# A change to a kernel

A Trainium2 kernel in raw Bass. Each change is traced through the code before it is run; then its result is given, and at the end why.

## The inputs

From the reference program:

~~~python
kernel_name = 'mk_macaron_d4_jaxref_r8_7e680e'
~~~

The reference program's inputs, by name, type and shape:

~~~text
L0_attn_x: float32 [4, 1024, 128]
L0_attn_Wq: float32 [128, 128]
L0_attn_Wk: float32 [128, 128]
L0_attn_Wv: float32 [128, 128]
L0_attn_Wfc: float32 [128, 128]
L0_ffn_router_w: float32 [8, 128]
L0_ffn_w1: float32 [8, 512, 128]
L0_ffn_b1: float32 [8, 512]
L0_ffn_w2: float32 [8, 128, 512]
L0_ffn_b2: float32 [8, 128]
L1_attn_w_qkv: float32 [128, 384]
L1_attn_w_out: float32 [128, 128]
L1_attn_b_out: float32 [128]
L1_ffn_w_gate: int32 [384, 128]
L1_ffn_w_up: int32 [384, 128]
L1_ffn_w_down: int32 [128, 384]
L2_attn_Wq: float32 [128, 128]
L2_attn_bq: float32 [128]
L2_attn_Wk: float32 [128, 128]
L2_attn_bk: float32 [128]
L2_attn_Wv: float32 [128, 128]
L2_attn_bv: float32 [128]
L2_attn_gamma: float32 []
L2_ffn_router_w: float32 [128, 8]
L2_ffn_router_b: float32 [8]
L2_ffn_w1: float32 [8, 128, 512]
L2_ffn_b1: float32 [8, 512]
L2_ffn_w2: float32 [8, 512, 128]
L2_ffn_b2: float32 [8, 128]
L3_attn_time_maa_x: float32 [128]
L3_attn_time_maa_w: float32 [128]
L3_attn_time_maa_k: float32 [128]
L3_attn_time_maa_v: float32 [128]
L3_attn_time_maa_r: float32 [128]
L3_attn_time_maa_g: float32 [128]
L3_attn_time_maa_w1: float32 [128, 160]
L3_attn_time_maa_w2: float32 [5, 32, 128]
L3_attn_time_decay: float32 [128]
L3_attn_time_decay_w1: float32 [128, 64]
L3_attn_time_decay_w2: float32 [64, 128]
L3_attn_time_faaaa: float32 [16, 8]
L3_attn_W_r: float32 [128, 128]
L3_attn_W_k: float32 [128, 128]
L3_attn_W_v: float32 [128, 128]
L3_attn_W_g: float32 [128, 128]
L3_attn_W_o: float32 [128, 128]
L3_attn_ln_gamma: float32 [128]
L3_attn_ln_beta: float32 [128]
L3_ffn_W_r: float32 [128, 128]
L3_ffn_W_k: float32 [128, 128]
L3_ffn_W_v: float32 [128, 128]
L3_ffn_mu_r: float32 [128]
L3_ffn_mu_k: float32 [128]
~~~

## The kernel

This version passes the check below. Parts that the changes do not touch are left out, as marked.

~~~python
from contextlib import ExitStack
import numpy as np
import concourse.bass as bass
import concourse.mybir as mybir
F32 = mybir.dt.float32
BF16 = mybir.dt.bfloat16
I32 = mybir.dt.int32
U32 = mybir.dt.uint32
ALU = mybir.AluOpType
ACT = mybir.ActivationFunctionType
AX = mybir.AxisListType
P = 128
B, S, D = 4, 1024, 128
T = B * S
CH = 512
TPC = CH // P
NCH = T // CH
# ... lines 18 to 23 left out
TOPK = 2
# ... lines 25 to 35 left out
def need(eng, sem, count):
    if isinstance(count, int) and count <= 0:
        return
    eng.wait_ge(sem, count)
# ... lines 40 to 43 left out
class Chain:
    def __init__(self, eng, sem, start):
        self.eng, self.sem, self.count = eng, sem, start
# ... lines 47 to 49 left out
    def wait(self):
        need(self.eng, self.sem, self.count)
# ... lines 52 to 69 left out
def open_net(nc, st, ins):
    n = Net()
    n.ins = ins
    def sb(name, shape, dt=F32):
        return st.enter_context(nc.sbuf_tensor(name, shape, dt))
    n.x = sb("x", [P, T])
    n.xnT = [sb("xnT0", [P, T]), sb("xnT1", [P, T])]
    n.pos = sb("pos", [P, NTT * TOPK], U32)
# ... lines 78 to 95 left out
    n.banks = st.enter_context(nc.psum_tensor("bank", [P, 8, 512], F32))
    n.bank = [n.banks[:, i, :] for i in range(8)]
# ... lines 98 to 112 left out
class Norm:
    def __init__(self, nc, st, net, tag, dest, route, across=False, settled=False, joint=False, deep=False, by_act=False):
        self.across, self.settled, self.joint = across, settled, joint
        def sb(name, shape, dt=F32):
            return st.enter_context(nc.sbuf_tensor(f"{tag}_norm_{name}", shape, dt))
        def sem(name):
            return st.sem(f"{tag}_norm_{name}")
        self.nc, self.net, self.dest, self.route = nc, net, dest, route
# ... lines 121 to 139 left out
        self.tbank, self.rbank = net.bank[6], net.bank[7]
        self.var_ready, self.rstd_ready, self.xn_ready = sem("var_ready"), sem("rstd_ready"), sem("xn_ready")
        self.turned, self.kept, self.x_whole = sem("turned"), sem("kept"), sem("x_whole")
# ... lines 143 to 213 left out
    def spread(self, act, c):
        nc = self.nc
        act.wait_ge(self.shift_ready, c + 1)
        if self.route:
            need(act, self.turned, c - XRING + 1)
            need(act, self.scattered[c % XRING], 16 * TPC * TOPK * (c // XRING))
        elif not self.settled:
            need(act, self.turned, c - self.depth + 1)
# ... lines 222 to 226 left out
    def spread_tile(self, act, c, i):
        if i == 0:
            act.wait_ge(self.shift_ready, c + 1)
            need(act, self.turned, c - self.depth + 1)
# ... lines 231 to 236 left out
    def pick(self, dve, c, bias):
# ... lines 238 to 264 left out
        nc.vector.tensor_tensor(self.gap[:], self.m2[:], self.m1[:], ALU.subtract).then_inc(self.gap_ready, 1)
# ... lines 266 to 282 left out
    def place(self, dve, c):
        nc = self.nc
        own = Chain(dve, self.own_route, c * 23 + 17)
        pos = self.view(self.net.pos, c, TOPK)
# ... lines 287 to 302 left out
        nc.vector.tensor_scalar(pos, self.row_of[:], 1.0, None, ALU.mult).then_inc(self.placed, 1)
    def table(self, dve):
        nc, net = self.nc, self.net
# ... lines 306 to 317 left out
        for half in (0, E):
            step.then(nc.vector.tensor_tensor(self.dcnt[:, half:half + E - 1], self.cnt[:, 1:E], self.cnt[:, 0:E - 1], ALU.subtract))
        step.then(nc.vector.tensor_tensor(self.dcnt[:, E - 1:E], self.cnt[:, 0:1], self.cnt[:, E - 1:E], ALU.subtract))
# ... lines 321 to 348 left out
        step.then(nc.vector.tensor_tensor(self.sl[:], self.sr[:], self.sc[:], ALU.subtract))
# ... lines 350 to 354 left out
        step.then(nc.vector.tensor_tensor(net.slot_row[:], self.sr[:], net.slot_skip[:], ALU.subtract))
# ... lines 356 to 399 left out
    def scatter(self, pool, c, tiles=range(TPC)):
        pool.wait_ge(self.placed, c + 1)
        pool.wait_ge(self.doubled, 2 * (c + 1))
        for i in tiles:
            for k in range(TOPK):
                n = self.tile_at(c, i) * TOPK + k
                self.nc.gpsimd.indirect_dma_start(
                    out=self.net.xs_rows, out_offset=bass.IndirectOffsetOnAxis(ap=self.net.pos[:, n:n + 1], axis=0),
# ... lines 408 to 411 left out
    def turn(self, pe, c):
        pe.wait_ge(self.xn_ready, c + 1)
        if not self.settled:
            need(pe, self.kept, c)
        xn = self.turned_rows(c)
        for i in range(TPC):
            s = slice(i * P, (i + 1) * P)
            ins = self.nc.tensor.transpose(self.tbank[:, s], xn[:, i, :], self.net.ident[:])
        ins.then_inc(self.turned, 1)
# ... lines 421 to 428 left out
        nc, net = self.nc, self.net
# ... lines 430 to 448 left out
    def keep(self, act, c, spread=True):
        if spread:
            self.spread(act, c)
        act.wait_ge(self.turned, c + 1)
        if self.route:
            need(act, self.logits_ready, c)
            self.nc.scalar.activation(self.xs[:], self.tbank[:], ACT.Copy).then_inc(self.kept, 1)
            rows = self.xn[:, c % XRING]
            self.nc.scalar.activation(rows[:, 1, :, 0:D], rows[:, 0, :, 0:D], ACT.Copy).then_inc(self.doubled, 1)
            self.nc.scalar.activation(rows[:, :, :, D], self.view(self.net.back_row, c, TOPK).rearrange("p t k -> p k t"),
                                      ACT.Copy).then_inc(self.doubled, 1)
        else:
            self.nc.scalar.activation(self.view(self.dest, c), self.tbank[:].rearrange("p (t d) -> p t d", d=D),
                                      ACT.Copy).then_inc(self.kept, 1)
# ... lines 463 to 469 left out
    def all_pe(self, pe, c, rw=None):
        self.turn(pe, c)
# ... lines 472 to 503 left out
def load_stage(nc, net, router):
    ins = net.ins
    with Scope(nc) as st:
# ... lines 507 to 510 left out
        set_up, zeros_set, cleared = st.sem("constants_set"), st.sem("zeros_set"), st.sem("rows_cleared")
# ... lines 512 to 560 left out
        def _(pool):
# ... lines 562 to 564 left out
            nc.gpsimd.memset(net.euler[:], float(np.e)).then_inc(set_up, 1)
# ... lines 566 to 570 left out
        def _(pe):
            pe.wait_ge(first_loaded, 16 * len(first))
            pe.wait_ge(set_up, 1)
            def body(c, depth):
# ... lines 575 to 577 left out
                norm.turn(pe, c)
# ... lines 579 to 605 left out
def moe_stage(nc, net, tag, layer, func, front=None):
    with Scope(nc) as st:
        norm = front.norm if front else None
        part = Part(nc, st, tag)
# ... lines 610 to 618 left out
        w_kept, turned, xT_kept, hid_ready, hb_ready, hs_ready, y_ready, y_kept, row_step, bias_gated = (
# ... lines 620 to 622 left out
        hbank, tbank, ybank = net.bank[0:2], net.bank[2:4], net.bank[4:6]
# ... lines 624 to 626 left out
        def slot_values(eng, table, i, largest):
            return nc.values_load_multi_w_load_instructions(
                table[0:1, i:i + GROUP], [eng.engine], min_val=0, max_val=largest,
# ... lines 630 to 646 left out
        def _(pe):
            def turn(i):
                pe.wait_ge(loaded[i % RING], 16 * (i // RING + 1))
                need(pe, xT_kept, i - 1)
                nc.tensor.transpose(tbank[i % 2][:, 0:P], xr[:, i % RING, 0:D], net.ident[:]).then_inc(turned, 1)
# ... lines 652 to 667 left out
            turn(0)
            turn(1)
            for s in range(SLOTS + 2):
                if s < SLOTS:
                    hidden(s)
                if s + 2 < SLOTS:
                    turn(s + 2)
# ... lines 675 to 679 left out
                if norm and s == TURN:
                    norm.turn(pe, 0)
        @block.scalar
        def _(act):
            def prepare(i):
                need(act, hid_ready, i - WRING + 1)
                nc.scalar.activation(wr[:, i % WRING, :], w1[:, bass.ds(first[i % GROUP], FF)], ACT.Copy).then_inc(w_kept, 1)
                act.wait_ge(turned, i + 1)
                nc.scalar.activation(xT[:, i % 3, :], tbank[i % 2][:, 0:P], ACT.Copy).then_inc(xT_kept, 1)
# ... lines 689 to 715 left out
        def _(dve):
# ... lines 717 to 743 left out
            step.then(nc.vector.tensor_tensor(spare[:], net.spare_row, spare[:], ALU.subtract))
# ... lines 745 to 767 left out
H = 16
HD = D // H
class Part:
    def __init__(self, nc, st, tag):
        self.nc, self.st, self.tag = nc, st, tag
    def sb(self, name, shape, dt=F32):
        return self.st.enter_context(self.nc.sbuf_tensor(f"{self.tag}_{name}", shape, dt))
    def sem(self, name):
        return self.st.sem(f"{self.tag}_{name}")
class Returned:
    def __init__(self, nc, st, net, tag, dest, bank, across=False, bufs=3):
        self.nc, self.net, self.BUFS = nc, net, bufs
        part = Part(nc, st, tag + "_in")
        self.norm = Norm(nc, st, net, tag + "_in", dest, False, across=across, deep=bufs > 1)
        self.norm.tbank = bank
# ... lines 783 to 804 left out
    def turns_in(self, bank):
        self.norm.tbank = bank
def head_mix_stage(nc, net, tag, src, dest, router, front):
    with Scope(nc) as st:
        norm = Norm(nc, st, net, tag, dest, True)
        front.turns_in(net.bank[6])
        part = Part(nc, st, tag)
# ... lines 812 to 822 left out
        qkv_bank, s_bank, m_bank, y_bank = net.bank[0:2], net.bank[2:4], net.bank[4:6], net.bank[6]
# ... lines 824 to 840 left out
        def _(pe):
# ... lines 842 to 863 left out
            def turn_mixed(c):
# ... lines 865 to 867 left out
                for i in range(TPC):
                    s = slice(i * P, (i + 1) * P)
                    ins = nc.tensor.transpose(y_bank[:, s], mixed_tiles[:, c % 2, s], net.ident[:])
                ins.then_inc(mix_turned, 1)
            def project(c):
                pe.wait_ge(mixT_kept, c + 1)
                for i in range(TPC):
                    s = slice(i * P, (i + 1) * P)
# ... lines 876 to 878 left out
            for n in range(-3, NTT):
# ... lines 880 to 889 left out
                if after == 2:
                    pe.wait_ge(y_added, c)
                    norm.turn(pe, c - 1)
# ... lines 893 to 897 left out
                if n == -1:
                    front.norm.turn(pe, 1)
                if coming(n, 3):
                    need(pe, norm.kept, c)
                    front.norm.turn(pe, c + 2)
# ... lines 903 to 909 left out
        def _(act):
            def keep(n):
# ... lines 912 to 914 left out
                nc.scalar.activation(kv[:, n % KV, :], qkv_bank[n % 2][:, at:at + 2 * D], ACT.Copy).then_inc(kv_kept, 1)
# ... lines 916 to 923 left out
            def keep_mix(c):
                need(act, y_ready, c)
                act.wait_ge(mix_turned, c + 1)
                nc.scalar.activation(mixT[:], y_bank[:], ACT.Copy).then_inc(mixT_kept, 1)
# ... lines 928 to 991 left out
        def _(dve):
# ... lines 993 to 1003 left out
            def below_top(n):
# ... lines 1005 to 1010 left out
                nc.vector.tensor_tensor(grid(logit[:, n % 2, :], H), s, bcast(grid(top[:, n % 2, :], 1), [P, H, H]),
                                        ALU.subtract).then_inc(logit_ready, 1)
# ... lines 1013 to 1087 left out
def swiglu_stage(nc, net, tag, src, dest, router, preload=(), front=None):
    with Scope(nc) as st:
        norm = Norm(nc, st, net, tag, dest, router is not None, joint=router is not None)
        router = router or Router()
        part = Part(nc, st, tag)
        powers = Powers(nc, net, part) if norm.route else None
        if front:
            front.turns_in(net.bank[5])
# ... lines 1096 to 1112 left out
        def _(pe):
            def gate_up(c, j):
                if front and j == 0:
                    pe.wait_ge(front.kept, c + 1)
                for w, banks in ((net.L1_wg, (0, 1, 0)), (net.L1_wu, (2, 3, 2))):
                    need(pe, h_ready, c * HC + (1 if j == 2 else 0))
                    ins = nc.tensor.matmul(net.bank[banks[j]][:], w[:, j * P:(j + 1) * P],
                                           src[:, bass.ds(c * CH, CH)], start=True, stop=True)
                ins.then_inc(gu_ready, 1)
            def down(c):
                pe.wait_ge(h_ready, (c + 1) * HC)
                need(pe, y_added, c)
                for i in range(TPC):
                    for j in range(HC):
                        ins = nc.tensor.matmul(net.bank[4][:, i * P:(i + 1) * P], hs[:, j, i * P:(i + 1) * P],
                                               net.L1_wd[:, j, :], start=(j == 0), stop=(j == HC - 1))
                ins.then_inc(y_ready, 1)
            def body(c, depth):
# ... lines 1131 to 1134 left out
                if depth > 0:
                    norm.turn(pe, c - 1)
                if front and c == 0:
                    front.norm.turn(pe, 1)
# ... lines 1139 to 1144 left out
                if front and c + 2 < NCH:
                    front.norm.turn(pe, c + 2)
# ... lines 1147 to 1156 left out
        def _(act):
            def silu(c, j):
                need(act, h_ready, c * HC + j - 1)
                act.wait_ge(gu_ready, c * HC + j + 1)
                nc.scalar.activation(sg[:, j % 2, :], net.bank[(0, 1, 0)[j]][:], ACT.Silu).then_inc(silu_ready, 1)
# ... lines 1162 to 1205 left out
        def _(dve):
            def mult(c, j):
                need(dve, y_ready, c)
                dve.wait_ge(silu_ready, c * HC + j + 1)
                nc.vector.tensor_tensor(hs[:, j, :], sg[:, j % 2, :], net.bank[(2, 3, 2)[j]][:],
                                        ALU.mult).then_inc(h_ready, 1)
            def add(c):
                x = net.x[:, bass.ds(c * CH, CH)]
                dve.wait_ge(y_ready, c + 1)
                nc.vector.scalar_tensor_tensor(x, net.bank[4][:], 0.5, x, ALU.mult, ALU.add).then_inc(y_added, 1)
# ... lines 1216 to 1231 left out
                mult(c, 0)
                if gates:
                    norm.pick(dve, c - 2, router.rb)
                    norm.mark(dve, c - 2)
                if coming:
                    front.combine(dve, c + 2)
                mult(c, 1)
                if before and not norm.route:
                    norm.apply(dve, c - 1)
                if coming:
                    front.stats(dve, c + 2)
                mult(c, 2)
                if powers and c == 1:
                    powers.squares(dve)
                    powers.raise_bit(dve, 0)
                if before and norm.route:
                    norm.apply(dve, c - 1)
                if gates:
                    norm.weigh(dve, c - 2, marked=True)
                    norm.place(dve, c - 2)
                if coming:
                    front.norm.apply(dve, c + 2)
                if powers and c > 0:
                    powers.raise_bit(dve, c)
                add(c)
                norm.stats(dve, c)
            def tail(c):
                if norm.route:
                    norm.pick(dve, c - 1, router.rb)
                    norm.mark(dve, c - 1)
                    powers.mask(dve)
                norm.apply(dve, c)
                if norm.route:
                    norm.weigh(dve, c - 1, marked=True)
                    norm.place(dve, c - 1)
                    norm.pick(dve, c, router.rb)
                    norm.weigh(dve, c)
                    norm.place(dve, c)
                    norm.table(dve)
            deep_rounds(body, tail)
HPB = S // CH
TPB = S // P
NPART = 3
Q_RUNS = ((0, 3, 0, 0), (3, 2, 1, 0), (5, 1, 2, 0))
K_RUNS = ((0, 3, 0, 1), (3, 2, 0, 1), (5, 1, 0, 1))
NS = 6
KROWS = NS * HD
GROUP_ROWS = P // 2
QRING = 4
HRING = 2 * QRING
LEAD = 2
MROWS = 3
VCOL = 32
HEADS_SUMMED = 3
SUM_COLS = HEADS_SUMMED * (HD + 1)
def slot(t, h, start, rows):
    at = (h // 2 % 2) * GROUP_ROWS + start
    return t[at:at + rows, (h // 4 * 2 + h % 2) % QRING, :]
NLOADS = len(Q_RUNS) + len(K_RUNS)
def load_head(net, sp, q_parts, k_parts, b, h):
    for parts, t, runs in ((q_parts, net.Q, Q_RUNS), (k_parts, net.K, K_RUNS)):
        for at, count, p, step in runs:
            rows = parts[p:p + (count if step else 1), h * HD:(h + 1) * HD, b * S:(b + 1) * S]
            sp.dma_start(slot(t, h, at * HD, count * HD),
                         rows if step else rows.broadcast_to([count, HD, S])).then_inc(net.heads_loaded[h % HRING], 16)
def rope_stage(nc, net, tag, src, q_parts, k_parts):
    with Scope(nc) as st:
        part = Part(nc, st, tag)
        cos, sin = net.cos, net.sin
        rot = {w: part.sb(f"{w}_cos", [P, CH]) for w in "qk"}
        rot2 = {w: part.sb(f"{w}_sin", [P, CH]) for w in "qk"}
        full = {w: part.sb(f"{w}_full", [P, NPART, CH]) for w in "qk"}
        split = {w: part.sb(f"{w}_parts", [P, 2, NPART, CH], BF16) for w in "qk"}
        set_up, heads_clear, qk_ready, v_ready, turned = (
            part.sem(k) for k in ("set_up", "heads_clear", "qk_ready", "v_ready", "turned"))
        part_in = {w: part.sem(f"{w}_part_in") for w in "qk"}
        part_out = {w: part.sem(f"{w}_part_out") for w in "qk"}
        v_kept = part.sem("v_kept")
        stored = [part.sem(f"parts_stored{hf}") for hf in range(HPB)]
        block = st.block()
# ... lines 1312 to 1328 stand in the diff
            for hf in range(HPB):
                sp.wait_ge(stored[hf], 16 * 2 * NPART * B)
        @block.tensor
        def _(pe):
            def body(c, b, hf):
                xc = src[:, c * CH:(c + 1) * CH]
                for n in range(4):
                    need(pe, turned, 2 * (c - 1) + n // 2 + 1)
                    nc.tensor.matmul(net.bank[n][:], net.L1_wqk[:, n, :], xc, start=True, stop=True).then_inc(qk_ready, 1)
                need(pe, v_kept, c)
                for i in range(TPC):
                    t = slice(i * P, (i + 1) * P)
                    ins = nc.tensor.matmul(net.bank[4][:, t], xc[:, t], net.L1_wv[:], start=True, stop=True)
                ins.then_inc(v_ready, 1)
# ... lines 1343 to 1392 stand in the diff
        norm = Norm(nc, st, net, tag, dest, False)
        part = Part(nc, st, tag)
        RING = 5
        PAIRS = TPB // 2
        AHEAD = H - 2
        NMRING = 3
        SPANS = (3, 3, 3, 3, 2, 2)
        V1 = HD + 1
        UNITS = B * H
        MCOLS = MROWS * TPB
        TURN_AT, GATHER_AT, END_AT = 4, 4, 6
        PV_LAG = 3
        pT = part.sb("pT", [P, RING, S])
        nm = part.sb("nm", [P, NMRING, TPB])
        rem = part.sb("m_rem", [P, 2, TPB])
        mcols = part.sb("m_cols", [P, NMRING, MROWS, TPB], BF16)
        ident16 = part.sb("ident16", [P, P], BF16)
        mparts = part.sb("m_parts", [MCOLS, 2, P], BF16)
        rd = part.sb("rden", [P, 2, TPB, HEADS_SUMMED])
        vb = part.sb("vb", [P, H, TPB, VCOL])
        sums = part.sb("sums", [P, CH])
        pv_sel = part.sb("pv_sel", [P, HPB * SUM_COLS])
        o = part.sb("o", [P, 2, TPB, D])
        oT = part.sb("oT", [P, S])
        loaded = net.heads_loaded
        m_rows = [part.sem(f"m_rows{n}") for n in range(2)]
        experts = part.sem("experts_loaded")
        (sel_loaded, v_clear, v_ready, a_ready, a_used, nm_split, split_step, s_ready, s_used, pv_step, sums_kept,
         over_step, y_added) = (part.sem(k) for k in (
             "sel_loaded", "v_clear", "v_ready", "a_ready", "a_used", "nm_split", "split_step", "s_ready", "s_used",
             "pv_step", "sums_kept", "over_step", "y_added"))
        pv_bank = net.bank[6]
        block = st.block()
        first_of = [sum(SPANS[:g]) for g in range(len(SPANS))]
        def a_bank(n):
            return net.banks[:, 2 * (n % 2):2 * (n % 2) + 2, :]
        def s_bank(n):
            return net.bank[(4, 5, 7)[n % 3]]
        def span(h):
            g = max(g for g in range(len(SPANS)) if first_of[g] <= h)
            return g, h - first_of[g], SPANS[g]
        def opens(h):
            return span(h)[1] == 0
        def closes(h):
            g, at, size = span(h)
            return at == size - 1
        def closed(u):
            if u < 0:
                return 0
            b, h = divmod(u, H)
            return b * len(SPANS) + span(h)[0] + (1 if closes(h) else 0)
        def ahead(b, h):
            if h < H:
                return b, h
            return None if is_last(b, B) else (b + 1, h - H)
        def before(b, h):
            if h > 0:
                return b, h - 1
            return None if is_first(b) else (b - 1, H - 1)
        def chunk(b, hf):
            return b * HPB + hf
        def p_at(b, h, kt):
            return ((b * H + h) * TPB + kt) % RING
        a_place, s_place = {}, {("max", 0, 0): 0}
        for v in range(LEAD):
            for qt in range(TPB):
                a_place["row", *divmod(v, H), qt] = len(a_place)
        for u in range(UNITS):
            b, h = divmod(u, H)
            for kt in range(TPB):
                if u + LEAD < UNITS:
                    a_place["row", *divmod(u + LEAD, H), kt] = len(a_place)
                for hf in range(HPB):
                    s_place["score", b, h, kt, hf] = len(s_place)
                if kt == TURN_AT and u + 1 < UNITS:
                    s_place["max", *divmod(u + 1, H)] = len(s_place)
                if kt == GATHER_AT and u > 0 and closes((u - 1) % H):
                    a_place["sums", *divmod(u - 1, H)] = len(a_place)
                if kt == END_AT and b > 0:
                    if h in (0, 1):
# ... lines 1473 to 1478 left out
        for hf in range(HPB):
            s_place["o", B - 1, hf] = len(s_place)
        for hf in range(HPB):
            a_place["y", B - 1, hf] = len(a_place)
        for hf in range(HPB):
            s_place["xn", B - 1, hf] = len(s_place)
        @block.sync
        def _(sp):
            def rows(b, h):
                sp.wait_ge(s_used, s_place["max", b, h] + 1)
                for n in range(MROWS):
                    dst = slot(net.Q, h, KROWS + n, 1).rearrange("r (a t) -> r a t", t=P)
                    sp.dma_start(dst, mparts[n * TPB:(n + 1) * TPB, h % 2, :]).then_inc(m_rows[h % 2], 16)
            def body(b):
                for h in range(H):
                    rows(b, h)
                    fetched = ahead(b, h + HRING - 1)
                    if fetched:
                        last = before(b, h)
                        if last:
                            sp.wait_ge(s_ready, s_place["score", *last, TPB - 1, HPB - 1] + 1)
# ... lines 1500 to 1511 left out
        def _(pe):
# ... lines 1513 to 1518 left out
            def big(b, h, qt, hf):
# ... lines 1520 to 1523 left out
                ins = nc.tensor.matmul(out[:, hf, :], slot(net.Q, h, 0, KROWS)[:, qt * P:(qt + 1) * P],
                                       slot(net.K, h, 0, KROWS)[:, hf * CH:(hf + 1) * CH], start=True, stop=True)
                if hf == HPB - 1:
                    ins.then_inc(a_ready, 1)
            def turn(b, h):
                v = b * H + h
                out = take_s(s_place["max", b, h])
                pe.wait_ge(nm_split, v + 1)
                nc.tensor.matmul(out[0:MCOLS, 0:P], mcols[:, v % NMRING].rearrange("p n q -> p (n q)"), ident16[:],
                                 start=True, stop=True).then_inc(s_ready, 1)
            def small(b, h, kt, hf):
# ... lines 1535 to 1537 left out
                nc.tensor.matmul(out[:], slot(net.K, h, 0, KROWS + MROWS)[:, kt * P:(kt + 1) * P],
                                 slot(net.Q, h, 0, KROWS + MROWS)[:, hf * CH:(hf + 1) * CH],
                                 start=True, stop=True).then_inc(s_ready, 1)
            def pv(row):
# ... lines 1542 to 1544 left out
                if pair == 0 and half == 0:
                    pe.wait_ge(v_ready, unit + 1)
                    need(pe, sums_kept, closed(unit - 1))
                if half == 0:
                    pe.wait_ge(s_used, s_place["score", b, h, 2 * pair + 1, HPB - 1] + 1)
                cols = slice(half * CH // 2, (half + 1) * CH // 2)
                for odd in range(2):
                    kt = 2 * pair + odd
                    for hf in range(HPB):
                        at = (odd * HPB + hf) * VCOL
# ... lines 1555 to 1560 left out
            def gather(b, h):
# ... lines 1562 to 1566 left out
                W = HPB * SUM_COLS
# ... lines 1568 to 1571 left out
            def turn_o(b, hf):
                out = take_s(s_place["o", b, hf])
                pe.wait_ge(a_used, a_place["sums", b, H - 1] + 1)
                for i in range(TPC):
                    ins = nc.tensor.transpose(out[:, i * P:(i + 1) * P], o[:, b % 2, i * HPB + hf, :], net.ident[:])
                ins.then_inc(s_ready, 1)
            def project(b, hf):
                out = take_a(a_place["y", b, hf])
                pe.wait_ge(s_used, s_place["o", b, hf] + 1)
                for i in range(TPC):
                    t = slice(hf * CH + i * P, hf * CH + (i + 1) * P)
# ... lines 1583 to 1598 left out
            def body(b):
                if is_first(b):
                    for h in range(LEAD):
                        for qt in range(TPB):
                            for hf in range(HPB):
                                big(b, h, qt, hf)
                            if h == 1 and qt == 3:
                                turn(b, 0)
                for h in range(H):
                    fetched, last, turned = ahead(b, h + LEAD), before(b, h), ahead(b, h + 1)
                    for kt in range(TPB):
                        for hf in range(HPB):
# ... lines 1611 to 1613 left out
                        if kt == TURN_AT and turned:
                            turn(*turned)
# ... lines 1616 to 1628 left out
        def _(act):
            def exp(b, h, kt):
                need(act, pv_step, ((b * H + h) * TPB + kt - RING) // 2 + 1)
                for hf in range(HPB):
# ... lines 1633 to 1636 left out
            def keep_max(b, h):
# ... lines 1638 to 1640 left out
                nc.scalar.activation(mparts[:, h % 2, :], s_bank(n)[0:MCOLS, 0:P], ACT.Copy).then_inc(s_used, 1)
            def evacuate(b, h):
# ... lines 1643 to 1647 left out
                nc.scalar.activation(sums[:], pv_bank[:], ACT.Copy).then_inc(sums_kept, 1)
            def keep_o(b, hf):
# ... lines 1650 to 1653 left out
                nc.scalar.activation(oT[:, hf * CH:(hf + 1) * CH], s_bank(n), ACT.Copy).then_inc(s_used, 1)
            def keep_norm(b, hf):
                n = s_place["xn", b, hf]
                act.wait_ge(s_ready, n + 1)
                nc.scalar.activation(norm.view(dest, chunk(b, hf)), s_bank(n).rearrange("p (t d) -> p t d", d=D),
                                     ACT.Copy).then_inc(s_used, 1)
            def spread(b, hf, i):
                c = chunk(b, hf)
                if i == 0:
                    act.wait_ge(norm.shift_ready, c + 1)
                    if c > 0:
                        act.wait_ge(s_ready, s_place["xn", *divmod(c - 1, HPB)] + 1)
# ... lines 1666 to 1677 left out
            def body(b):
                if is_first(b):
                    keep_max(b, 0)
                for h in range(H):
                    last, turned = before(b, h), ahead(b, h + 1)
                    for kt in range(TPB):
                        exp(b, h, kt)
                        if kt == TURN_AT and turned:
                            keep_max(*turned)
# ... lines 1687 to 1696 left out
        def _(pool):
            def split_max(b, h):
# ... lines 1699 to 1704 left out
                for n in range(MROWS - 1):
                    steps.then(nc.gpsimd.tensor_copy(parts[:, n, :], left))
                    steps.wait()
                    steps.then(nc.gpsimd.tensor_tensor(rem[:, n, :], left, parts[:, n, :], ALU.subtract))
# ... lines 1709 to 1711 left out
            def copy_v(b, h):
                need(pool, pv_step, ((b - 1) * H + h + 1) * PAIRS)
                nc.gpsimd.tensor_copy(vb[:, h, :, span(h)[1] * V1:(span(h)[1] + 1) * V1],
                                      net.v1[:, bass.ds(b * TPB, TPB), h * (HD + 1):(h + 1) * (HD + 1)]).then_inc(v_ready, 1)
# ... lines 1716 to 1750 left out
        def _(dve):
# ... lines 1752 to 1758 left out
            def over(b, h):
# ... lines 1760 to 1763 left out
                if g == 0 and b > 1:
                    dve.wait_ge(s_ready, s_place["o", b - 2, HPB - 1] + 1)
                pv = a_bank(n)[:, 0, 0:TPC * HPB * SUM_COLS].rearrange(
# ... lines 1767 to 1811 left out
        self.nc, self.net = nc, net
# ... lines 1813 to 1843 left out
def decay_stage(nc, net, tag, src, dest, router):
    with Scope(nc) as st:
        norm = Norm(nc, st, net, tag, dest, True, across=True, joint=True)
        front = Returned(nc, st, net, tag, src, net.bank[6], across=True)
        part = Part(nc, st, tag)
# ... lines 1849 to 1852 left out
        v1, state = part.sb("v1", [P, 2, B, W1]), part.sb("state", [P, 2, B, W1])
        den, rden, y = part.sb("den", [P, B]), part.sb("rden", [P, B]), part.sb("y", [P, B, D])
        set_up, qk_ready, kv_ready, qk_kept, kv_biased, weighted, a_ready, at_ready = (
            part.sem(k) for k in ("set_up", "qk_ready", "kv_ready", "qk_kept", "kv_biased", "weighted", "a_ready", "at_ready"))
# ... lines 1857 to 1860 left out
        qk_bank, kv_bank, num_bank = net.bank[0:2], net.bank[2:4], net.bank[4:6]
# ... lines 1862 to 1873 left out
        def _(pe):
            def turn_front(n):
                need(pe, norm.kept, n - 3)
                front.norm.turn(pe, n)
            def proj(n):
                pe.wait_ge(front.kept, n + 1)
                need(pe, qk_kept, 2 * n)
                nc.tensor.matmul(qk_bank[0][:], net.L2_wq[:], norm.view(src, n), start=True, stop=True).then_inc(qk_ready, 1)
                nc.tensor.matmul(qk_bank[1][:], net.L2_wkv[:, 0:D], norm.view(src, n), start=True,
                                 stop=True).then_inc(qk_ready, 1)
# ... lines 1884 to 1897 left out
            def update(n):
                pe.wait_ge(weighted, n + 1)
                for b in range(B):
                    ins = nc.tensor.matmul(kv_bank[b // 2][:, (b % 2) * W1:(b % 2 + 1) * W1], kd[:, n % 2, b, :],
                                           v1[:, n % 2, b, :], start=True, stop=True)
                ins.then_inc(state_ready, 1)
            def sums(n):
# ... lines 1905 to 1907 left out
                for b in range(B):
                    out = num_bank[b // 2][:, (b % 2) * W1:(b % 2 + 1) * W1]
                    nc.tensor.matmul(out, aT[:, b, :], v1[:, n % 2, b, :], start=True, stop=False)
# ... lines 1911 to 1916 left out
            pe.wait_ge(set_up, 1)
# ... lines 1918 to 1920 left out
            for n in range(NCH):
# ... lines 1922 to 1926 left out
                if n > 0:
                    pe.wait_ge(front.kept, min(n + 3, NCH))
                    norm.turn(pe, n - 1)
# ... lines 1930 to 1941 left out
        def _(act):
            def relu(n):
                need(act, a_ready, n - 1)
                need(act, weighted, n - 1)
                act.wait_ge(qk_ready, 2 * n + 1)
                nc.scalar.activation(grid(qT, n), qk_bank[0][:], ACT.Relu, bias=net.L2_bq[:]).then_inc(qk_kept, 1)
                act.wait_ge(qk_ready, 2 * n + 2)
# ... lines 1949 to 1967 left out
        def _(pool):
# ... lines 1969 to 1974 left out
            nc.gpsimd.memset(v1[:], 1.0)
            nc.gpsimd.memset(state[:], 0.0).then_inc(set_up, 1)
# ... lines 1977 to 1999 left out
        def _(dve):
            def weight(n):
# ... lines 2002 to 2005 left out
                for m in range(2):
# ... lines 2007 to 2009 left out
                    ins = nc.vector.tensor_tensor(pair(v1[:, n % 2], m)[:, :, 0:D], kv[:, :, D:2 * D],
# ... lines 2011 to 2049 left out
            dve.wait_ge(set_up, 1)
# ... lines 2051 to 2084 left out
def rwkv_ffn_stage(nc, net, tag, src, dest, weights, out=None):
    with Scope(nc) as st:
        norm = Norm(nc, st, net, tag, dest, False) if dest is not None else None
        part = Part(nc, st, tag)
        front = Returned(nc, st, net, tag, src, net.bank[5]) if norm else None
# ... lines 2090 to 2094 left out
        k_bank, r_bank, y_bank = (net.bank[0], net.bank[3]), (net.bank[1], net.bank[4]), (net.bank[2], net.bank[7])
# ... lines 2096 to 2111 left out
        def _(pe):
            def keys(c):
                begins = c % HPB == 0
# ... lines 2115 to 2122 left out
                pe.wait_ge(late_kept, c // HPB + 1)
                for i in range(TPC):
                    at = c * CH + i * P
                    before = late[:, c // HPB % 2, :] if begins and i == 0 else src[:, at - 1:at + P - 1]
# ... lines 2127 to 2130 left out
            def values(c):
                pe.wait_ge(squared, c + 1)
                need(pe, y_added, c - 1)
                for i in range(TPC):
                    t = slice(i * P, (i + 1) * P)
# ... lines 2136 to 2138 left out
            for c in range(-1, NCH + 2):
                if 0 <= c < NCH:
                    keys(c)
                if front and c + 1 < NCH:
                    front.norm.turn(pe, c + 1)
                if 0 <= c - 1 < NCH:
                    values(c - 1)
                if norm and 0 <= c - 2:
                    norm.turn(pe, c - 2)
        @block.scalar
        def _(act):
            def first_tile_late(c):
# ... lines 2151 to 2154 left out
                nc.scalar.activation(late[:, c // HPB % 2, 1:P], src[:, c * CH:c * CH + P - 1], ACT.Copy).then_inc(late_kept, 1)
# ... lines 2156 to 2163 left out
            for c in range(-2, NCH + 2):
# ... lines 2165 to 2170 left out
                if 0 <= c < NCH:
# ... lines 2172 to 2175 left out
                    if c + 1 < NCH and (c + 1) % HPB == 0:
# ... lines 2177 to 2195 left out
        def _(dve):
            def fold():
# ... lines 2198 to 2201 left out
                for old, now, w in ((k_old, k_now, net.L3_fk), (r_old, r_now, net.L3_fr)):
                    mine.then(nc.vector.tensor_tensor(old[:], w[:], now[:], ALU.subtract))
# ... lines 2204 to 2231 left out
NMIX = 5
# ... lines 2233 to 2235 left out
class TimeMixWeights:
    def __init__(self, nc, net, part):
        self.net = net
# ... lines 2239 to 2253 left out
    def wait(self, eng):
        eng.wait_ge(self.loads, 16 * len(self.mats))
def time_mix_stage(nc, net, tag, src, dest, weights):
    with Scope(nc) as st:
        norm = Norm(nc, st, net, tag, dest, False)
        part = Part(nc, st, tag)
        W, K, V, R, G = range(NMIX)
# ... lines 2261 to 2278 left out
        k_ready, r_ready, v_ready, g_ready = (part.sem(f"{k}_ready") for k in "krvg")
        k_kept, r_kept, v_kept, g_kept = (part.sem(f"{k}_kept") for k in "krvg")
# ... lines 2281 to 2286 left out
        rep_bank, k_bank, r_bank, v_bank, g_bank = net.bank[0:2], net.bank[2], net.bank[3], net.bank[4], net.bank[5]
        w_bank, out_bank, y_bank = net.bank[1], net.bank[6], net.bank[7]
        MIX_BANK = {W: g_bank, K: k_bank, V: v_bank, R: r_bank, G: g_bank}
        names = ["td_decay", "u", "ln_gamma", "ln_beta", "maa_x", "maa_w", "maa_k", "maa_v", "maa_r", "maa_g"]
        vec = {k: vecs[:, i:i + 1] for i, k in enumerate(names)}
# ... lines 2292 to 2295 left out
        def _(pe):
            weights.wait(pe)
            def hidden(c):
# ... lines 2299 to 2301 left out
                need(pe, v_kept, c)
                nc.tensor.matmul(v_bank[0:TM, :], w1[:, P:P + TM], x3[:], start=True, stop=True).then_inc(m_ready, 1)
            def mix(c, f):
                pe.wait_ge(m_kept, 2 * c + (1 if f in (W, K) else 2))
# ... lines 2306 to 2320 left out
            def linear(c, k, f, bank, ready):
                pe.wait_ge(mixed, NMIX * c + f + 1)
                nc.tensor.matmul(bank[:], W_[k][:], xm[:, f, :], start=True, stop=True).then_inc(ready, 1)
# ... lines 2324 to 2350 left out
            def project(c):
                pe.wait_ge(yg_ready, c + 1)
                for i in range(TPC):
                    t = slice(i * P, (i + 1) * P)
# ... lines 2355 to 2357 left out
            for f in (W, K, V):
                mix(0, f)
            for c in range(NCH):
# ... lines 2361 to 2365 left out
                linear(c, "k", K, k_bank, k_ready)
# ... lines 2367 to 2371 left out
                linear(c, "v", V, v_bank, v_ready)
# ... lines 2373 to 2375 left out
                for j in range(HD):
                    if j + 2 < HD:
                        repeat(c, j + 2)
                    if j == HD - 1 and c > 0:
                        norm.turn(pe, last)
# ... lines 2381 to 2387 left out
                    if j == 4 and c + 1 < NCH:
                        mix(c + 1, W)
                        mix(c + 1, K)
# ... lines 2391 to 2396 left out
            norm.turn(pe, c)
        @block.scalar
        def _(act):
# ... lines 2400 to 2416 left out
            def keep(c, dst, bank, ready, kept):
                act.wait_ge(ready, c + 1)
                nc.scalar.activation(dst[:], bank[:], ACT.Copy).then_inc(kept, 1)
            def squares(c):
                act.wait_ge(yc_ready, c + 1)
                nc.scalar.activation(yc[:], y_bank[:], ACT.Copy).then_inc(yc_kept, 1)
# ... lines 2423 to 2439 left out
            for c in range(NCH):
# ... lines 2441 to 2451 left out
                keep(c, vT, v_bank, v_ready, v_kept)
# ... lines 2453 to 2481 left out
        def _(dve):
# ... lines 2483 to 2486 left out
            def first_mix(c):
                begins = c % HPB == 0
                cur = tokens(c)
                if begins:
                    chain.then(nc.vector.tensor_scalar(xx[:, 0:1], cur[:, 0:1], -1.0, None, ALU.mult))
                    chain.then(nc.vector.tensor_tensor(xx[:, 1:CH], cur[:, 0:CH - 1], cur[:, 1:CH], ALU.subtract))
                else:
                    chain.then(nc.vector.tensor_tensor(xx[:], src[:, c * CH - 1:(c + 1) * CH - 1], cur, ALU.subtract))
# ... lines 2495 to 2505 left out
            def add_bonus(c):
                dve.wait_ge(v_kept, c + 1)
# ... lines 2508 to 2510 left out
            def begin_state(c):
                need(dve, rs_ready, scans(c, 0))
                if c % HPB == 0:
# ... lines 2514 to 2549 left out
            for c in range(NCH):
# ... lines 2551 to 2554 left out
                mix(c, K)
# ... lines 2556 to 2581 left out
def rotary_attention(nc, net, tag, src, dest, router):
    with Scope(nc) as st:
        part = Part(nc, st, tag)
        q_parts, k_parts = (nc.dram_tensor(f"{tag}_{w}_parts", [NPART, P, T], BF16, kind="Internal").ap() for w in "qk")
        net.heads_loaded = [part.sem(f"heads_loaded{n}") for n in range(HRING)]
        net.v1 = part.sb("v1", [P, T // P, H * (HD + 1)])
        net.Q, net.K = part.sb("Q", [P, QRING, S], BF16), part.sb("K", [P, QRING, S], BF16)
        rope_stage(nc, net, tag + "_rope", src, q_parts, k_parts)
        attention_stage(nc, net, tag, dest, q_parts, k_parts, router)
def experts_then(nc, net, tag, layer, func, next_tag, src, bufs, next_stage):
    with Scope(nc) as st:
        front = Returned(nc, st, net, next_tag, src, net.bank[6], bufs=bufs)
        moe_stage(nc, net, tag, layer, func, front)
        next_stage(front)
def rotary_tables(nc, net, st):
    net.cos, net.sin = (st.enter_context(nc.sbuf_tensor(k, [P, S], F32)) for k in ("cos", "sin"))
    return (net.cos, net.ins["cos"]), (net.sin, net.ins["sin"])
def build(nc, ins, out):
    with Scope(nc) as st:
        net = open_net(nc, st, ins)
# ... lines 2602 to 2604 left out
        net.w1 = experts.enter_context(nc.sbuf_tensor("w1", [P, E, FF], F32))
        net.bs = experts.enter_context(nc.sbuf_tensor("bs", [P, E, BCOLS], F32))
        net.w2 = experts.enter_context(nc.sbuf_tensor("w2", [P, E, FC, D], F32))
# ... lines 2608 to 2622 left out
        for n, stage in enumerate(stages[:STAGES]):
# ... lines 2624 to 2636 left out
def lay_out(inputs):
# ... lines 2638 to 2659 left out
    turned = (np.arange(H)[:, None] * HD + half[None, :]).reshape(-1)
    wq, wk = w[:, 0:D], w[:, D:2 * D]
    a["L1_wqk"] = np.stack([wq, wq[:, turned], wk, wk[:, turned]], axis=1)
# ... lines 2663 to 2684 left out
    exponents = np.concatenate([np.maximum(t[None, :] - t[:, None], 0), np.tile(t + 1, (P, 1)),
                                (P - 1 - t)[:, None], np.full((P, 1), P)], axis=1)
# ... lines 2687 to 2696 left out
    a["cos"] = np.tile(np.repeat(np.cos(angles), 2, axis=1).T, (H, 1))
    a["sin"] = np.tile(np.repeat(np.sin(angles), 2, axis=1).T * sign[:, None], (H, 1))
    f, e = np.divmod(np.arange(HPB * SUM_COLS), SUM_COLS)
    a["pv_sel"] = (np.arange(P)[:, None] % (HPB * VCOL) == (f * VCOL + e)[None, :]).astype(np.float32)
# ... lines 2701 to 2722 left out
~~~

## The check

Each version is built for the chip and then run in the instruction-level simulator with its race detector on. The run must end, and the outputs must be finite and agree with the reference within bounds. A version can fail by a data race, a semaphore race, a deadlock, NaN or inf, wrong values, a read of memory that it has not written, or a refusal by the build. The simulator fills memory that was never written with NaN and refuses most reads of bytes that still belong to an earlier tile.

## Change 1, to the kernel above

~~~diff
--- before.py
+++ after.py
@@ -1312,17 +1312,23 @@
         def batches(eng, body):
             for c in range(NCH):
                 body(c, c // HPB, c % HPB)
+        def made(w, c, p):
+            if w == "k":
+                return c * NPART + p + 1
+            if p == 0:
+                return max(c * NPART, 1)
+            return c * NPART + 2 if p == 1 else min((c + 1) * NPART + 1, NCH * NPART)
         @block.sync
         def _(sp):
             def body(c, b, hf):
                 for p in range(NPART):
                     for w, dst in (("q", q_parts), ("k", k_parts)):
-                        sp.wait_ge(part_out[w], c * NPART + p + 1)
+                        sp.wait_ge(part_out[w], made(w, c, p))
                         sp.dma_start(dst[p, :, c * CH:(c + 1) * CH], split[w][:, hf, p, :]).then_inc(stored[hf], 16)
                 if c == HPB - 1:
                     for n in range(HPB):
                         sp.wait_ge(stored[n], 16 * 2 * NPART)
-                    sp.wait_ge(heads_clear, 1)
+                    sp.wait_ge(heads_clear, 2)
                 if c >= HPB - 1 and c - HPB + 1 < HRING - 1:
                     load_head(net, sp, q_parts, k_parts, 0, c - HPB + 1)
             batches(sp, body)
@@ -1343,50 +1349,63 @@
             batches(pe, body)
         @block.scalar
         def _(act):
+            def part(c, w, p):
+                act.wait_ge(part_in[w], made(w, c, p))
+                nc.scalar.activation(split[w][:, c % HPB, p, :], full[w][:, p, :], ACT.Copy).then_inc(part_out[w], 1)
             def body(c, b, hf):
                 need(act, stored[hf], 16 * 2 * NPART * b)
-                for p in range(NPART):
-                    for w in "qk":
-                        act.wait_ge(part_in[w], c * NPART + p + 1)
-                        nc.scalar.activation(split[w][:, hf, p, :], full[w][:, p, :], ACT.Copy).then_inc(part_out[w], 1)
-                    if p == 0:
-                        if c == 0:
-                            act.wait_ge(set_up, 1)
-                        act.wait_ge(v_ready, c + 1)
-                        v = net.v1[:].rearrange("p t (h e) -> p t h e", e=HD + 1)[:, c * TPC:(c + 1) * TPC, :, 0:HD]
-                        nc.scalar.activation(v, net.bank[4][:].rearrange("p (t h d) -> p t h d", h=H, d=HD),
-                                             ACT.Copy).then_inc(v_kept, 1)
+                part(c, "q", 0)
+                if c > 0:
+                    part(c - 1, "q", 2)
+                part(c, "k", 0)
+                part(c, "q", 1)
+                part(c, "k", 1)
+                if c == 0:
+                    act.wait_ge(set_up, 1)
+                act.wait_ge(v_ready, c + 1)
+                v = net.v1[:].rearrange("p t (h e) -> p t h e", e=HD + 1)[:, c * TPC:(c + 1) * TPC, :, 0:HD]
+                nc.scalar.activation(v, net.bank[4][:].rearrange("p (t h d) -> p t h d", h=H, d=HD),
+                                     ACT.Copy).then_inc(v_kept, 1)
+                part(c, "k", 2)
             batches(act, body)
-        def rest(eng, c, w, p, hf):
-            eng.wait_ge(part_in[w], c * NPART + p)
-            eng.wait_ge(part_out[w], c * NPART + p)
+            part(NCH - 1, "q", 2)
+        def rest(eng, c, w, p):
+            eng.wait_ge(part_in[w], made(w, c, p - 1))
+            eng.wait_ge(part_out[w], made(w, c, p - 1))
         @block.gpsimd
         def _(pool):
             nc.gpsimd.memset(net.v1[:], 1.0).then_inc(set_up, 1)
-            nc.gpsimd.memset(net.K[:], 1.0)
-            nc.gpsimd.memset(net.Q[:], 0.0).then_inc(heads_clear, 1)
             def body(c, b, hf):
                 for p in range(1, NPART):
-                    rest(pool, c, "k", p, hf)
+                    rest(pool, c, "k", p)
                     nc.gpsimd.tensor_tensor(full["k"][:, p, :], full["k"][:, p - 1, :], split["k"][:, hf, p - 1, :],
                                             ALU.subtract).then_inc(part_in["k"], 1)
             batches(pool, body)
         @block.vector
         def _(dve):
+            def turn(c, n, w):
+                pos = slice(c % HPB * CH, (c % HPB + 1) * CH)
+                dve.wait_ge(qk_ready, 4 * c + 2 * n + 2)
+                nc.vector.tensor_tensor(rot[w][:], net.bank[2 * n][:], cos[:, pos], ALU.mult)
+                nc.vector.tensor_tensor(rot2[w][:], net.bank[2 * n + 1][:], sin[:, pos], ALU.mult).then_inc(turned, 1)
+                if c > 0:
+                    dve.wait_ge(part_out[w], made(w, c - 1, 1))
+                dve.wait_ge(turned, 2 * c + n + 1)
+                nc.vector.tensor_tensor(full[w][:, 0, :], rot[w][:], rot2[w][:], ALU.add).then_inc(part_in[w], 1)
+            def remainder(c, p):
+                rest(dve, c, "q", p)
+                nc.vector.tensor_tensor(full["q"][:, p, :], full["q"][:, p - 1, :], split["q"][:, c % HPB, p - 1, :],
+                                        ALU.subtract).then_inc(part_in["q"], 1)
             def body(c, b, hf):
-                pos = slice(hf * CH, (hf + 1) * CH)
-                for n, w in enumerate("qk"):
-                    dve.wait_ge(qk_ready, 4 * c + 2 * n + 2)
-                    nc.vector.tensor_tensor(rot[w][:], net.bank[2 * n][:], cos[:, pos], ALU.mult)
-                    nc.vector.tensor_tensor(rot2[w][:], net.bank[2 * n + 1][:], sin[:, pos], ALU.mult).then_inc(turned, 1)
-                    need(dve, part_out[w], NPART * c)
-                    dve.wait_ge(turned, 2 * c + n + 1)
-                    nc.vector.tensor_tensor(full[w][:, 0, :], rot[w][:], rot2[w][:], ALU.add).then_inc(part_in[w], 1)
-                for p in range(1, NPART):
-                    rest(dve, c, "q", p, hf)
-                    nc.vector.tensor_tensor(full["q"][:, p, :], full["q"][:, p - 1, :], split["q"][:, hf, p - 1, :],
-                                            ALU.subtract).then_inc(part_in["q"], 1)
+                turn(c, 0, "q")
+                if c > 0:
+                    remainder(c - 1, 2)
+                turn(c, 1, "k")
+                remainder(c, 1)
+            nc.vector.memset(net.K[:], 1.0).then_inc(heads_clear, 1)
+            nc.vector.memset(net.Q[:], 0.0).then_inc(heads_clear, 1)
             batches(dve, body)
+            remainder(NCH - 1, 2)
 def attention_stage(nc, net, tag, dest, q_parts, k_parts, router):
     with Scope(nc) as st:
         assert router is None
~~~

### Trace

1. Hunks in order.
 - New `made(w, c, p)` gives the semaphore count of a part; SP waits use it on `part_out`.
 - `heads_clear` wait goes from 1 to 2.
 - ACT: `part` helper, new order; q part 2 of chunk c-1 moves into body c, with a tail call after the loop; V copy moves between k parts 1 and 2.
 - `rest` uses `made(w, c, p - 1)`.
 - Pool loses the memsets of `net.K`, `net.Q`; DVE gains them, each with an increment of `heads_clear`.
 - DVE: `turn`, `remainder`; the wait before writing `full[w][:, 0, :]` becomes `made(w, c - 1, 1)` in place of `NPART * c`; tail `remainder(NCH - 1, 2)`.

2. Does `made` number the q parts as they are executed? NCH = 4096/512 = 8, NPART = 3. ACT q order: q0(0)=1, q1(0)=2; body 1: q0(1)=3, q2(0)=4, q1(1)=5; body 2: 6, q2(1)=7, 8; body 7: 21, q2(6)=22, 23; tail 24. `made`: q0 gives 1, 3, 6, 21; q1 gives 2, 5, 8, 23; q2 gives 4, 7, 22 and min(25, 24)=24. DVE increments of `part_in["q"]`: turn(0), remainder(0,1), turn(1), remainder(0,2), remainder(1,1): 1 to 5 in the same order. Both q semaphores have one incrementing engine, so the numbering is exact.

3. Are q buffers overwritten early? `full["q"]` plane 0: turn(c) waits `part_out` 3c-1, which is q1(c-1); that part waited for remainder(c-1,1), the last reader of plane 0. Plane 1: remainder(c,1) waits `part_out` 3c, past q1(c-1) at 3c-1; the other reader, remainder(c-1,2), is earlier on DVE, and the wait on `turned` 2c+2 in turn(c,1) lies between. Plane 2: remainder(c,2) waits 3c+2, past q2(c-1) at 3c+1. All three close.

4. Is `split["q"]` safe with the delayed part? part(c-1,"q",2) in body c writes slot (c-1)%2; body c-1 already waited `stored[(c-1)%2]` for 96*((c-1)//2), all six DMAs of c-3. For c = 7's tail, body 7 waited 96*3. The DVE reader remainder(c-2,2) has number 3c-2, below the 3c+2 that part(c,"q",1) waits for; for plane 0, remainder(c-2,1) at 3c-4 is below 3c. Closed.

5. Can the delayed q part deadlock SP? SP body 0 waits `part_out["q"]` 4, made in ACT body 1, whose `need` is 96*0. SP body 1 waits 7, made in ACT body 2, which first needs `stored[0]` 96: the six DMAs of chunk 0, all released by count 4. DVE waits on ACT only for parts that precede in ACT's order. For c = 7, SP waits 24, made by the tail, which needs `remainder(7,2)`, itself waiting 23. No cycle.

6. Heads: DVE memsets of K and Q issue before DVE's batches, each adds 1, so 2 means both have landed; SP waits 2 before `load_head`. Both buffers are bf16 SBUF, legal for VectorE. Removing them from Pool leaves `net.v1` with `set_up`, still awaited by ACT before its first V copy. Closed.

7. Now k. `made("k", c, p)` = 3c+p+1. `part_in["k"]` has two incrementing engines: DVE in turn(c,1,"k") (meant as 3c+1) and Pool twice (meant as 3c+2, 3c+3). The removed `need(dve, part_out[w], NPART * c)` made DVE wait 3c, which is k2(c-1), and k2(c-1) waits `part_in["k"]` 3c, so all Pool increments of c-1 had come. The new wait is `made("k", c-1, 1)` = 3c-1, only k1(c-1). With c = 1: DVE waits `part_out["k"]` 2.

8. Does the weaker wait endanger data plane 0? Its readers are part(0,"k",0) and Pool's p=1 subtract; part(0,"k",1) waited `part_in["k"]` 2, which includes Pool's p=1. Plane 0 itself is free. The counts are the remaining question.

9. Counts at c = 1. After `part_out["k"]` = 2, Pool's `rest(pool, 0, "k", 2)` passes (`part_in` 2, `part_out` 2) and its p=2 subtract writes `full["k"][:, 2, :]` and adds 1, meant as 3. The same `part_out` = 2 lets DVE's add for turn(1,1,"k") add 1, meant as 4. ACT's `part(0, "k", 2)` waits `part_in["k"]` 3. Either increment supplies the third count.

10. Does anything else order DVE's add after Pool's subtract? DVE before it: turn(1,"q") waits `qk_ready` 6, `part_out["q"]` 2, `turned` 3; remainder(0,2) waits q counts 2 and 2; turn(1,"k") waits `qk_ready` 8, `part_out["k"]` 2, `turned` 4. PE's matmuls for chunk 1 wait `turned`, and its earlier `need(pe, v_kept, 0)` is nothing; even for later c the `v_kept` copy on ACT precedes k2. ACT's q0(1), which does follow k2(0), is not awaited by DVE before this add: remainder(1,1) comes after it. So no path leads from Pool's p=2 subtract to DVE's add.

11. Middle and last trips: c = 4, DVE waits 11 and adds the intended 13th, while Pool's 12th is open and k2(3) waits 12; c = 7, DVE waits 20, Pool's 21st is open. The same overlap occurs for every c from 1 to 7. If DVE came first, ACT would read plane 2 before or during Pool's write: a data race as a consequence. On a typical schedule DVE has five tensor operations to do for chunk c, so Pool may well come first and the values may be right; the engines, which the Trainium skill's architecture page describes as independent processors synchronized only through semaphores, get no order from that.

12. Weighing: q numbering, storage and head clearing hold. The fault is the `part_in["k"]` wait at 3c, which DVE or Pool can meet, structurally present for c = 1 to 7 regardless of timing. The possible data race on `full["k"][:, 2, :]` follows only from it. The forecast is a semaphore race.

Verdict before the run: it fails with a semaphore race (chance of passing: 9 in 100).

### Result

The version failed with a semaphore race.

~~~text
SemaphoreRace: DVE (I-18251) increments semaphore 173:attn1_rope_k_part_in from 3 to 4 and is not ordered after Activation (I-18062)'s wait for it >= 3, which can be met by Pool (I-18177) (incremented it to 3) and also by this update: on hardware the wait may pass after either.
~~~

## Trying a fix

Step 9 found it: semaphore 173 is `part_in["k"]`, and DVE's 3-to-4 increment is the add in `turn(1, 1, "k")`, unordered with Pool's third, which Activation's wait for 3 counts. The add must follow Pool's increment. A DVE wait for `NPART * c` supplies that and keeps the relaxed `part_out` wait.

~~~diff
--- before.py
+++ after.py
@@ -1391,4 +1391,6 @@
                 if c > 0:
                     dve.wait_ge(part_out[w], made(w, c - 1, 1))
+                    if w == "k":
+                        dve.wait_ge(part_in[w], NPART * c)
                 dve.wait_ge(turned, 2 * c + n + 1)
                 nc.vector.tensor_tensor(full[w][:, 0, :], rot[w][:], rot2[w][:], ALU.add).then_inc(part_in[w], 1)
~~~

Before its own add, DVE can see `3c` only when all Pool increments through chunk c-1 have arrived, so increment `3c + 1` follows everything Activation's wait counted. Pool's last subtract needs only earlier k parts, so no cycle forms. Plane reuse stays covered by `part_out`. The risk is that the order lies after the counted increments rather than after Activation's wait, or that a hidden second fault shows; both look small. Chance of passing: 93 in 100.

The patched version passed the check.

The run confirms that the new DVE wait removes the semaphore race, and the check found no second fault; the patched version was not run on a chip. It is a cure: it gives up only the overlap of DVE's k add with Pool's last subtract of the chunk before. "Pool's third" is to be read as the third increment of the semaphore, which is Pool's second. The q side needs no such wait, since DVE alone raises `part_in["q"]`.

## Why change 1 failed

The rule is that of a wait for at least a count: an increment that it did not count is safe when ordered after the wait, or after the increments that it counted. The message and the tools' settled behaviour give it. Before the change, `need(dve, part_out[w], NPART * c)` protected these lines through ACT's last k part.

A chip could be harmed: if DVE's add lands first, ACT may copy `full["k"][:, 2, :]` before Pool has finished it, giving wrong low parts of k. The code settles that possibility; the engines meet only through semaphores. The failing version was not run on a chip.

The trace in hindsight. The forecast was right. Steps 7, 9 and 10 decided it, and they hold: the weaker wait of 3c-1, the third count that DVE or Pool can supply, and the missing path from Pool's subtract to DVE's add. Recounted, 3c-1 is 2, 11 and 20 for c = 1, 4 and 7, as stated, and the q numbering of step 2 holds up to 24.

The pass of the patched version, which keeps the q numbering, the delayed q part and the memsets on DVE, fits steps 2 to 6. It also keeps the relaxed `part_out` wait for k, which fits step 8: plane 0 was free and only the counts were open. The data race of step 11 goes with the same missing order, so the patched version does not have it.

To carry over. When a wait is loosened because its buffer is already free, check whether it also kept two engines' increments of one semaphore in order; an increment that a wait for at least a count did not count, but that can supply its count, must be ordered after that wait, or after the increments that it counted, even where its own buffer is free.
